# A change to a kernel

A Trainium2 kernel in Tile for eight cores. Each change is traced through the code before it is run; then its result is given, and at the end why.

## The reference

~~~python
import numpy as np
import jax
import jax.numpy as jnp
def _softmax(x, axis=-1):
    return jax.nn.softmax(x, axis=axis)
def _gelu(x):
    return jax.nn.gelu(x, approximate=True)
def _silu(x):
    return jax.nn.silu(x)
def _sigmoid(x):
    return jax.nn.sigmoid(x)
def _layernorm(x, axis=-1, eps=1e-05):
    m = jnp.mean(x, axis=axis, keepdims=True)
    v = jnp.var(x, axis=axis, keepdims=True)
    return (x - m) / jnp.sqrt(v + eps)
def _scatter_add(tgt, idx, src, axis=0):
    return tgt.at[idx].add(src)
def _segment_sum(src, seg, n):
    return jax.ops.segment_sum(src, seg, n)
kernel_name = 'mk_rec_standalone_d1_rec_r8_23d28b'
def setup_float32(seed: int=0):
    np.random.seed(seed)
    _w = jnp.asarray
    def _rec_inputs():
        import jax
        import jax.numpy as jnp
        _rk = jax.random.key(0)
        r_inputs = -0.000611745 + 1.00059 * jax.random.normal(jax.random.fold_in(_rk, 1), (2048, 39, 16), jnp.float32)
        return r_inputs
    r_inputs = _rec_inputs()
    def _L0_rec_setup():
        import jax, jax.numpy as jnp
        import numpy as np
        B, M, K = (512, 39, 16)
        CIN_LAYERS = [128, 128, 128]
        key = jax.random.key(0)
        ks = jax.random.split(key, 8)
        inputs = jax.random.normal(ks[0], (B, M, K), jnp.float32)
        params = {}
        h = M
        for i, f in enumerate(CIN_LAYERS):
            params[f'W{i}'] = jax.random.normal(ks[1 + 2 * i], (h * M, f), jnp.float32) * 0.05
            params[f'b{i}'] = jnp.zeros((f,), jnp.float32)
            h = f // 2
        out_size = sum((f // 2 for f in CIN_LAYERS))
        params['W_lin'] = jax.random.normal(ks[7], (out_size, 1), jnp.float32) * 0.05
        return {'inputs': inputs, **params}
    _L0_rec_all = _L0_rec_setup()
    _L0_rec_in = {k: v for k, v in _L0_rec_all.items() if k in ('W0', 'b0', 'W1', 'b1', 'W2', 'b2', 'W_lin')}
    del _L0_rec_all
    return {'r_inputs': r_inputs, 'L0_rec_W0': _L0_rec_in['W0'], 'L0_rec_b0': _L0_rec_in['b0'], 'L0_rec_W1': _L0_rec_in['W1'], 'L0_rec_b1': _L0_rec_in['b1'], 'L0_rec_W2': _L0_rec_in['W2'], 'L0_rec_b2': _L0_rec_in['b2'], 'L0_rec_W_lin': _L0_rec_in['W_lin']}
def reference_float32(r_inputs, L0_rec_W0, L0_rec_b0, L0_rec_W1, L0_rec_b1, L0_rec_W2, L0_rec_b2, L0_rec_W_lin):
    import jax
    import jax.numpy as jnp
    def _L0_rec_ref(inputs, W0, b0, W1, b1, W2, b2, W_lin):
        import jax, jax.numpy as jnp
        import numpy as np
        B, M, K = (512, 39, 16)
        CIN_LAYERS = [128, 128, 128]
        Ws = [W0, W1, W2]
        bs = [b0, b1, b2]
        x0 = inputs
        prev = inputs
        results = []
        for i, f in enumerate(CIN_LAYERS):
            h = prev.shape[1]
            Wr = Ws[i].reshape(h, M, f)
            z = jax.nn.relu(jnp.einsum('bhk,bmk,hmf->bfk', prev, x0, Wr) + bs[i][None, :, None])
            half = f // 2
            results.append(z[:, :half])
            prev = z[:, half:]
        pooled = jnp.sum(jnp.concatenate(results, axis=1), axis=-1)
        return pooled @ W_lin
    y = _L0_rec_ref(r_inputs, L0_rec_W0, L0_rec_b0, L0_rec_W1, L0_rec_b1, L0_rec_W2, L0_rec_b2, L0_rec_W_lin)
    return y
_drawn_inputs = setup_float32
def setup_float32(seed=0):
    import zlib
    import numpy as np
    out = dict(_drawn_inputs(seed))
    spreads = {'L0_rec_b0': (0.0, 0.1), 'L0_rec_b1': (0.0, 0.1), 'L0_rec_b2': (0.0, 0.458)}
    factors = {}
    for name, (base, spread) in spreads.items():
        noise = np.random.default_rng([zlib.crc32(name.encode()), seed]).standard_normal(out[name].shape)
        drawn = base * np.exp(spread * noise) if base else spread * noise
        out[name] = jnp.asarray(drawn.astype(out[name].dtype))
    for name, factor in factors.items():
        out[name] = (out[name] * factor).astype(out[name].dtype)
    return out
def setup_inputs():
    return {k: jnp.asarray(v).astype(jnp.bfloat16) for k, v in setup_float32(0).items()}
def reference(**inputs):
    out = reference_float32(**{k: v.astype(jnp.float32) for k, v in inputs.items()})
    return jax.tree.map(lambda v: v.astype(jnp.bfloat16), out)
~~~

## The kernel

This version passes the check below.

~~~python
import ml_dtypes
import numpy as np
import concourse.bass as bass
from concourse import mybir
BF = mybir.dt.bfloat16
F32 = mybir.dt.float32
AF = mybir.ActivationFunctionType
ALU = mybir.AluOpType
ET = mybir.EngineType
NC = 8
N = 512
T = 19
R6 = 12
G = 10
def input_shard_spec():
    return {"r_inputs": (("core_a", "core_b", "hbm"), None, None)}
def _blocks():
    rows = [(0, a, divmod(40 * a, 39)) for a in range(39)]
    for d in range(1, 21):
        rows += [(d, a, divmod(40 * a + d, 39)) for a in range(38 if d < 20 else 19)]
    assert len({tuple(sorted(p)) for _, _, p in rows}) == 780 == len(rows)
    return rows
POS = (6, 0, 1, 2, 3, 4, 5)
def _constants():
    rows = _blocks()
    sums = np.zeros((128, 7, 128), np.float32)
    fold = np.zeros((128, 7, 39), np.float32)
    incid = sorted({(POS[r // 128], d) for r, (d, _, _) in enumerate(rows)})
    place = np.full((76, len(incid)), -1000.0, np.float32)
    spans = []
    for i, (pos, e) in enumerate(incid):
        t = POS.index(pos)
        for r, (d, a, (h, m)) in enumerate(rows):
            if e != d:
                continue
            if d == 0:
                both = [a] * (a < 38) + [37 + a] * (a > 0)
            else:
                both = [a, a + 19 if d == 20 else 38 + (a + d - 1) % 38]
            for k in both:
                place[k, i] = r - 128 * t
        ps = [r - 128 * t for r in range(len(rows)) if rows[r][0] == e and 0 <= r - 128 * t < 128]
        spans.append((min(ps), max(ps) + 1))
    for r, (d, a, (h, m)) in enumerate(rows):
        t, p = divmod(r, 128)
        for q in {h, m}:
            for col in (p, 64 + p) if t == 6 else (p,):
                sums[q, t, col] = sums[64 + q, t, col] = 1.0
            if h != m:
                fold[p, POS[t], q] -= 1.0
        if h == m:
            fold[p, POS[t], h] += 2.0 if h in (0, 38) else 1.0
    bf = lambda v: np.ascontiguousarray(v.reshape(v.shape[0], -1)).astype(ml_dtypes.bfloat16)
    count = np.tile(np.arange(128, dtype=np.float32), (76, 1))
    place = np.concatenate([bf(count), place.view(ml_dtypes.bfloat16)], 1)
    fold = np.pad(fold.reshape(128, -1), [(0, 0), (0, 89)])
    return incid, spans, bf(np.eye(128, dtype=np.float32)), bf(sums), bf(fold), place
def kernel(tc, ins, outs):
    nc = tc.nc
    x, out = ins["r_inputs"], outs[0]
    W0, W1, W2 = (ins[f"L0_rec_W{i}"] for i in range(3))
    b0, b1, b2 = (ins[f"L0_rec_b{i}"] for i in range(3))
    wlin = ins["L0_rec_W_lin"]
    incid, spans, ident_np, sums_np, fold_np, place_np = _constants()
    ident_d = nc.inline_tensor(ident_np, name="c_ident")
    sums_d = nc.inline_tensor(sums_np, name="c_sums")
    fold_d = nc.inline_tensor(fold_np, name="c_fold")
    place_d = nc.inline_tensor(place_np, name="c_place")
    NI = len(incid)
    xd = nc.dram_tensor("xd", [40, 4 * N], BF)
    xe = nc.dram_tensor("xe", [40 * 16, 256], BF)
    xe_c = xe[:, :].rearrange("(m k) b -> m (k b)", k=16)
    with (
        tc.tile_pool(name="const", bufs=1) as cp,
        tc.tile_pool(name="bx", bufs=3) as bp,
        tc.tile_pool(name="prod", bufs=5) as pp,
        tc.tile_pool(name="sq", bufs=2) as sp,
        tc.tile_pool(name="act", bufs=3) as ap,
        tc.tile_pool(name="pz", bufs=3, space=bass.MemoryType.PSUM) as pz,
        tc.tile_pool(name="ps", bufs=2, space=bass.MemoryType.PSUM) as ps,
        tc.tile_pool(name="py", bufs=1, space=bass.MemoryType.PSUM) as py,
        tc.manual_schedule(engines={ET.PE, ET.Activation, ET.DVE, ET.SP, ET.Pool}),
    ):
        zero = cp.tile([128, N], BF, name="zero")
        xn = cp.tile([128, 2, 1024], BF, name="xn")
        ident = cp.tile([128, 128], BF, name="ident")
        sums = cp.tile([128, 7, 128], BF, name="sums")
        fold = cp.tile([128, 7 * 39 + 89], BF, name="fold")
        sym = cp.tile([76, NI, 128], BF, name="sym")
        place = cp.tile([76, 128 + 2 * NI], BF, name="place")
        wn = cp.tile([76, 21, 128], BF, name="wn")
        w1 = cp.tile([128, T + 1, 128], BF, name="w1")
        w2 = cp.tile([128, T, 64], BF, name="w2")
        w2m = cp.tile([128, 128], BF, name="w2m")
        bias_b = cp.tile([128, 3], BF, name="bias_b")
        bias = cp.tile([128, 3], F32, name="bias")
        wl = cp.tile([128, 2, 32], BF, name="wl")
        xT = cp.tile([128, NC, N], BF, name="xT")
        junk = cp.tile([128, 1], F32, name="junk")
        ones = cp.tile([128, 1], BF, name="ones")
        def w0_rows(first, step):
            return bass.AP(tensor=W0[:, :].tensor, offset=W0[:, :].offset + first * 128,
                           ap=[[40 * 128, 38], [step * 128, 21], [1, 128]])
        xv = lambda bt: x[bt * 128:(bt + 1) * 128].rearrange("b m k -> b (m k)")
        flat = lambda v: v.rearrange("p t f -> p (t f)")
        nc.sync.dma_start(out=place[:], in_=place_d[:, :])
        nc.scalar.dma_start(out=xn[:, 0, 0:624], in_=xv(0))
        nc.sync.dma_start(out=ident[:], in_=ident_d[:, :])
        nc.sync.dma_start(out=xn[:, 1, 0:624], in_=xv(1))
        nc.sync.dma_start(out=flat(sums[0:39]), in_=sums_d[0:39])
        nc.sync.dma_start(out=flat(sums[64:103]), in_=sums_d[0:39])
        nc.sync.dma_start(out=wn[0:38], in_=w0_rows(0, 1))
        nc.sync.dma_start(out=wn[38:76], in_=w0_rows(40, -1))
        nc.sync.dma_start(out=fold[:], in_=fold_d[:, :])
        nc.gpsimd.memset(sym[:, 0:12], 0.0)
        nc.vector.memset(zero[:], 0.0)
        nc.vector.memset(xn[:, :, 624:1024], 0.0)
        nc.vector.memset(wl[:], 0.0)
        nc.vector.memset(ones[:], 1.0)
        nc.vector.memset(w2m[:], 0.0)
        nc.vector.memset(sym[:, 12:NI], 0.0)
        where = place[:, 128:128 + 2 * NI].bitcast(F32)
        def place_sym(g):
            for i, (t, d) in enumerate(incid):
                if t // 4 == g:
                    lo, hi = spans[i]
                    for base in (0, 64) if t == POS[6] else (0,):
                        nc.vector.tensor_scalar(out=sym[:, i, base + lo:base + hi], in0=place[:, lo:hi],
                                                scalar1=where[:, i:i + 1], scalar2=None, op0=ALU.is_equal)
        place_sym(0)
        place_sym(1)
        nc.scalar.activation(junk[:], zero[:, 0:1], AF.Square)
        col = lambda v, a, n: v[a:a + n].unsqueeze(1)
        nc.gpsimd.dma_start(out=bias_b[:, 0:1], in_=col(b0, 0, 128))
        nc.gpsimd.dma_start(out=bias_b[:, 1:2], in_=col(b1, 0, 128))
        nc.gpsimd.dma_start(out=wl[:, 0, 0:1], in_=wlin[0:128])
        for half in range(2):
            r = slice(64 * half, 64 * half + 64)
            nc.gpsimd.dma_start(out=bias_b[r, 2:3], in_=col(b2, 0, 64))
            nc.gpsimd.dma_start(out=wl[r, 1, 0:1], in_=wlin[128:192])
        def warm_up(n):
            warm = py.tile([128, N], F32, name="warm", tag="z2")
            for i in range(n):
                nc.tensor.matmul(warm[:], zero[:, 0:128], zero[:], start=True, stop=True)
        warm_up(7)
        bx, bm = {}, {}
        def bx_tile(c):
            if c not in bx:
                bx[c] = bp.tile([128, T, N], BF, name="b")
            return bx[c]
        def load_b(c, spans=((0, 5), (5, 10), (10, 15), (15, 19))):
            b = bx_tile(c)
            for lo, hi in spans:
                for half in range(2):
                    src = (xd if c < 4 else xe_c)[half * 20 + lo:half * 20 + hi, c * N:(c + 1) * N]
                    nc.sync.dma_start(out=b[half * 64:(half + 1) * 64, lo:hi],
                                      in_=src.unsqueeze(0).to_broadcast([64, hi - lo, N]))
        def load_m(j):
            bm[j] = bp.tile([128, N], BF, name="bm", bufs=2)
            for i in range(2):
                c = 2 * j + i
                src = (xd if c < 4 else xe_c)[19:20, c * N:(c + 1) * N].to_broadcast([64, N])
                nc.sync.dma_start(out=bm[j][64 * i:64 * i + 64], in_=src)
        def spread(out, c, cols):
            for i in range(4):
                k, bt = divmod(c * 4 + i, 2)
                xk = xn[:, bt].rearrange("p (m k) -> p k m", k=16)[:, k]
                for half in range(2):
                    nc.tensor.matmul(out[half * 64:half * 64 + 64, i * 128:(i + 1) * 128], cols(xk, half), ident[:],
                                     is_transpose=True, start=True, stop=True, tile_position=(0, 64 * half))
        def make_b(c, t, n, pool, tag, eng):
            b = bx_tile(c)
            s = pool.tile([128, 2, N], BF, name="mb", tag=tag)
            for i in range(n):
                spread(s[:, i], c, lambda xk, half: xk[:, 20 * half + t + i:20 * half + t + i + 1].to_broadcast([128, 64]))
            if eng is nc.vector:
                nc.vector.tensor_copy(out=b[:, t:t + n], in_=s[:, 0:n])
            else:
                nc.scalar.activation(b[:, t:t + n], s[:, 0:n], AF.Copy)
        def transpose(c, n, pool, tag):
            pt = pool.tile([128, n, N], BF, name="pt", tag=tag)
            for i in range(n):
                spread(pt[:, i], c + i, lambda xk, half: xk)
            nc.scalar.activation(xT[:, c:c + n], pt[:], AF.Copy)
        xe_s = cp.tile([128, 5, 256], BF, name="xe_s")
        def transpose_all():
            pa = pz.tile([128, 4, 256], BF, name="pa", tag="z")
            pb = py.tile([128, 1, 256], BF, name="pb", tag="z2")
            for i in range(5):
                for bt in range(2):
                    out = (pa if i < 4 else pb)[:, i % 4, bt * 128:(bt + 1) * 128]
                    nc.tensor.matmul(out, xn[:, bt, i * 128:(i + 1) * 128], ident[:],
                                     is_transpose=True, start=True, stop=True)
            nc.scalar.activation(xe_s[:, 0:4], pa[:], AF.Copy)
            nc.scalar.activation(xe_s[:, 4:5], pb[:], AF.Copy)
        def load_xt(c, n):
            for half in range(2):
                nc.sync.dma_start(out=xT[64 * half:64 * half + 40, c:c + n].rearrange("p c n -> p (c n)"),
                                  in_=xe_c[:, c * N:(c + n) * N])
        def store_xd(c, n):
            nc.sync.dma_start(out=xd[:, c * N:(c + n) * N], in_=xT[0:40, c:c + n].rearrange("p c n -> p (c n)"))
        sq = {}
        def sums_burst(parts):
            for i0 in range(0, len(parts), 2):
                s = ps.tile([128, 2, N], F32, name="s", tag="s")
                for i, (c, t) in enumerate(parts[i0:i0 + 2]):
                    nc.tensor.matmul(s[:, i], sums[64 * i:64 * i + 39, t], xT[64 * i:64 * i + 39, c],
                                     start=True, stop=True, tile_position=(64 * i, 0))
                c, t = parts[i0]
                if c not in sq:
                    sq[c] = sp.tile([128, 6, N], BF, name="sq")
                nc.scalar.activation(sq[c][:, t:t + 2], s[:], AF.Square)
        def sums_last(j):
            s = py.tile([128, N], F32, name="sl", tag="z2")
            for i in range(2):
                nc.tensor.matmul(s[64 * i:64 * i + 64], sums[64 * i:64 * i + 39, 6, 0:64],
                                 xT[64 * i:64 * i + 39, 2 * j + i], start=True, stop=True,
                                 tile_position=(64 * i, 64 * i))
            sq["last", j] = sp.tile([128, N], BF, name="sq6")
            nc.scalar.activation(sq["last", j][:], s[:], AF.Square)
        sf = [cp.tile([128, N], F32, name=f"sf{i}") for i in range(2)]
        for v in sf:
            nc.gpsimd.memset(v[:], 0.0)
        def gather_last(pairs):
            for h, op in ((7, ALU.bypass), (27, ALU.add)):
                for j in pairs:
                    for i in range(2):
                        c = 2 * j + i
                        nc.gpsimd.dma_start(out=sf[j % 2][64 * i:64 * i + R6], accum_op=op,
                                            in_=xe_c[h:h + R6, c * N:(c + 1) * N])
        def sums_part(j, part):
            a, b = 2 * j, 2 * j + 1
            if b < NC:
                tiles = [(c, t) for c in (a, b) for t in range(6)]
                sums_burst(tiles[4 * part:4 * part + 4])
                if part == 2 and j == 1:
                    sums_last(j)
                elif part == 2:
                    sq["last", j] = sp.tile([128, N], BF, name="sq6")
                    nc.scalar.activation(sq["last", j][:], sf[j % 2][:], AF.Square)
        wh = cp.tile([128, 7, 128], BF, name="wh")
        st = {}
        def evict_prev(z, layer, fast=False):
            a = ap.tile([128, N], BF, name=f"a{layer}")
            bcol = bias[:, layer:layer + 1]
            nc.scalar.activation(a[64:128], z[64:128], AF.Relu, bias=bcol[64:128])
            if fast:
                nc.vector.tensor_copy(out=a[0:64], in_=a[64:128])
            else:
                nc.scalar.activation(a[0:64], z[64:128], AF.Relu, bias=bcol[64:128])
            return a
        def evict_out(z, layer, r01):
            nc.scalar.activation(r01[64 * layer:64 * layer + 64], z[0:64], AF.Relu, bias=bias[0:64, layer:layer + 1])
        def evict(z, layer, r01):
            a = evict_prev(z, layer)
            evict_out(z, layer, r01)
            return a
        L0 = (1, 2, 3, 4, 5, 0)
        def l0_six(c, order=L0, z=None):
            first = z is None
            if first:
                z = pz.tile([128, N], F32, name="z", tag="z")
            for n, t in enumerate(order):
                nc.tensor.matmul(z[:], wh[:, POS[t]], sq[c][:, t], start=first and n == 0, stop=False)
            return z
        def l0_last(c, z, stop=True):
            i = c % 2
            nc.tensor.matmul(z[:], wh[64 * i:64 * i + 64, POS[6]], sq["last", c // 2][64 * i:64 * i + 64],
                             start=False, stop=stop, tile_position=(64 * i, 0))
        def r01_tile():
            return ap.tile([128, N], BF, name="r01", bufs=NC)
        def l0_out(c, z):
            r01 = r01_tile()
            st[c] = (evict(z, 0, r01), r01)
        W1v = W1[:, :].rearrange("(h m) f -> h m f", m=39)
        W2v = W2[:, :].rearrange("(h m) f -> h m f", m=39)
        transpose(0, 1, pz, "z")
        store_xd(0, 1)
        transpose(1, 1, pz, "z")
        nc.sync.dma_start(out=w1[0:64], in_=W1v[:, 0:20])
        nc.sync.dma_start(out=w1[64:128, 0:19], in_=W1v[:, 20:39])
        nc.sync.dma_start(out=w1[64:128, 19], in_=W1v[:, 19])
        store_xd(1, 1)
        sums_burst([(0, 0), (0, 1), (0, 2), (0, 3)])
        make_b(0, 0, 2, pz, "z", nc.vector)
        load_b(0, [(2, 5), (5, 10), (10, 15), (15, 19)])
        load_m(0)
        load_b(1)
        nc.vector.tensor_copy(out=bias[:], in_=bias_b[:])
        pw = [pz.tile([128, 4, 128], F32, name="pw", tag="z") for _ in range(2)]
        def symmetrize(g):
            for i, (t, d) in enumerate(incid):
                if t // 4 == g:
                    nc.tensor.matmul(pw[g][:, t % 4], sym[:, i], wn[:, d], start=i == 0 or incid[i - 1][0] != t,
                                     stop=i == NI - 1 or incid[i + 1][0] != t)
            n = 4 - g
            nc.vector.tensor_scalar(out=wh[:, 4 * g:4 * g + n], in0=pw[g][:, 0:n], scalar1=0.5, scalar2=None,
                                    op0=ALU.mult)
        symmetrize(0)
        sums_burst([(0, 4), (0, 5)])
        sums_last(0)
        symmetrize(1)
        sums_burst([(1, 0), (1, 1)])
        z = l0_six(0, (1, 2, 3))
        pf = py.tile([128, 128], F32, name="pf", tag="z2")
        for t in range(7):
            nc.tensor.matmul(pf[:], fold[:, 39 * t:39 * t + 128], wh[:, t], start=t == 0, stop=t == 6)
        nc.vector.tensor_copy(out=wh[0:39, POS[0]], in_=pf[0:39])
        sums_burst([(1, 2), (1, 3)])
        l0_last(0, z, False)
        l0_six(0, (4, 5), z)
        nc.tensor.matmul(z[:], wh[:, POS[0]], sq[0][:, 0], start=False, stop=True)
        a00, r00 = evict_prev(z, 0, True), r01_tile()
        st[0] = (a00, r00)
        sums_burst([(1, 4), (1, 5)])
        def products(a, b, lo, n):
            p = pp.tile([128, G, N], BF, name="p")
            nc.vector.tensor_tensor(out=p[:, 0:n], in0=b[:, lo:lo + n],
                                    in1=a[:].unsqueeze(1).to_broadcast([128, n, N]), op=ALU.mult)
            return [(p, i) for i in range(n)]
        def mm1(z, p, lo, n, first, last):
            for i in range(n):
                q, k = p[lo + i]
                nc.tensor.matmul(z[:], w1[:, lo + i], q[:, k], start=first and i == 0, stop=last and i == n - 1)
        def shared(prev):
            am = ap.tile([128, N], BF, name="am")
            for i in range(2):
                r = slice(64 * i, 64 * i + 64)
                nc.gpsimd.dma_start(out=am[r], in_=prev[i][r])
            return am
        def product_m(j, am):
            p = pp.tile([128, N], BF, name="pm", bufs=2)
            nc.vector.tensor_tensor(out=p[:], in0=bm[j][:], in1=am[:], op=ALU.mult)
            return p
        def mm1_m(z, i, p, first, last):
            r = slice(64 * i, 64 * i + 64)
            nc.tensor.matmul(z[:], w1[r, T], p[r], start=first, stop=last, tile_position=(64 * i, 0))
        def layer1(j, between):
            c0, c1 = 2 * j, 2 * j + 1
            am = shared((st[c0][0], st[c1][0]))
            if j == 1:
                gather_last((2, 3))
            zs = [pz.tile([128, N], F32, name="z", tag="z") for _ in range(2)]
            p = products(st[c0][0], bx[c0], 0, 10) + products(st[c0][0], bx[c0], 10, 9)
            pm = product_m(j, am)
            mm1(zs[0], p, 0, T, True, False)
            mm1_m(zs[0], 0, pm, False, True)
            mm1_m(zs[1], 1, pm, True, False)
            a0 = evict(zs[0], 1, st[c0][1])
            between()
            p = products(st[c1][0], bx[c1], 0, 10) + products(st[c1][0], bx[c1], 10, 9)
            mm1(zs[1], p, 0, T, False, True)
            return a0, evict(zs[1], 1, st[c1][1])
        def layer0(j):
            zs = [l0_six(c) for c in (2 * j, 2 * j + 1)]
            for i, z in enumerate(zs):
                l0_last(2 * j + i, z)
            prev = [evict_prev(z, 0) for z in zs]
            for i, z in enumerate(zs):
                st[2 * j + i] = (prev[i], r01_tile())
                evict_out(z, 0, st[2 * j + i][1])
        def layer1_start():
            a0, r0 = st[0]
            zc = pz.tile([128, N], F32, name="z", tag="z")
            z1 = l0_six(1, (1, 0, 2, 3))
            pt = py.tile([128, 2, N], BF, name="pt", tag="z2")
            spread(pt[:, 0], 2, lambda xk, half: xk)
            l0_six(1, (4, 5), z1)
            l0_last(1, z1)
            a1, r1 = evict_prev(z1, 0), r01_tile()
            evict_out(z, 0, r0)
            evict_out(z1, 0, r1)
            for lo, n in ((0, 5), (5, 5), (10, 5), (15, 4)):
                p = [None] * lo + products(a0, bx[0], lo, n)
                mm1(zc, p, lo, n, lo == 0, False)
                if lo == 0:
                    spread(pt[:, 1], 3, lambda xk, half: xk)
                    nc.scalar.activation(xT[:, 2:4], pt[:], AF.Copy)
                    store_xd(2, 2)
            pm = pp.tile([128, N], BF, name="pm", bufs=2)
            nc.vector.tensor_tensor(out=pm[0:64], in0=bm[0][0:64], in1=a0[0:64], op=ALU.mult)
            mm1_m(zc, 0, pm, False, True)
            st[1] = (a1, r1)
            out0 = evict_prev(zc, 1)
            evict_out(zc, 1, r0)
            nc.sync.dma_start(out=w2[0:64], in_=W2v[:, 0:19, 0:64])
            nc.sync.dma_start(out=w2[64:128], in_=W2v[:, 20:39, 0:64])
            for half in range(2):
                r = slice(64 * half, 64 * half + 64)
                nc.sync.dma_start(out=w2m[r, r], in_=W2v[:, 19, 0:64])
            zd = pz.tile([128, N], F32, name="z", tag="z")
            mm1(zd, products(a1, bx[1], 0, 5), 0, 5, True, False)
            nc.vector.tensor_tensor(out=pm[64:128], in0=bm[0][64:128], in1=a1[64:128], op=ALU.mult)
            mm1_m(zd, 1, pm, False, False)
            sums_part(1, 0)
            mm1(zd, [None] * 5 + products(a1, bx[1], 5, 5), 5, 5, False, False)
            transpose_all()
            load_b(2, [(0, 5)])
            nc.sync.dma_start(out=xe[:, :].rearrange("(i p) b -> p i b", p=128), in_=xe_s[:])
            load_b(2, [(5, 10)])
            load_xt(4, 2)
            load_b(2, [(10, 15), (15, 19)])
            sums_part(1, 1)
            pa = products(out0, bx[0], 0, 5)
            for lo, n in ((10, 5), (15, 4)):
                p = [None] * lo + products(a1, bx[1], lo, n)
                mm1(zd, p, lo, n, False, lo == 15)
            prev = evict_prev(zd, 1)
            pa += products(out0, bx[0], 5, 7) + products(out0, bx[0], 12, 7)
            sums_part(1, 2)
            evict_out(zd, 1, r1)
            return pa, out0, prev
        def layer2(z2, pa, pb, lo, hi, stop=False):
            for t in range(lo, hi):
                for i, p in enumerate((pa, pb)):
                    q, n = p[t]
                    nc.tensor.matmul(z2[64 * i:64 * i + 64], w2[:, t], q[:, n], start=t == 0,
                                     stop=stop and t == T - 1, tile_position=(0, 64 * i))
        def layer2_out(z2):
            r2 = ap.tile([128, N], BF, name="r2", bufs=NC // 2)
            nc.scalar.activation(r2[:], z2[:], AF.Relu, bias=bias[:, 2:3])
            return r2
        def z2_tile():
            return py.tile([128, N], F32, name="z2", tag="z2")
        pooled = []
        for j in range(NC // 2):
            c0, c1 = 2 * j, 2 * j + 1
            last = j + 1 == NC // 2
            def between():
                sums_part(j + 1, 2)
                if not last:
                    load_b(c0 + 2)
            if j == 0:
                pa, a0, a1 = layer1_start()
            else:
                a0, a1 = layer1(j, between)
                pa = products(a0, bx[c0], 0, 10) + products(a0, bx[c0], 10, 9)
            am = shared((a0, a1))
            pooled += [(st[c0][1], 0), (st[c1][1], 0)]
            if not last:
                layer0(j + 1)
                load_m(j + 1)
                load_b(c1 + 2)
                if j == 0:
                    load_xt(6, 2)
                sums_part(j + 2, 0)
                pb = products(a1, bx[c1], 0, 10) + products(a1, bx[c1], 10, 9)
                pm = product_m(j, am)
                z2 = z2_tile()
                layer2(z2, pa, pb, 0, T)
                sums_part(j + 2, 1)
                nc.tensor.matmul(z2[:], w2m[:], pm[:], start=False, stop=True)
                pooled.append((layer2_out(z2), 1))
        y4 = ps.tile([128, 256], F32, name="y4", tag="s")
        pieces = [(r, w, k) for r, w in pooled for k in range(2)]
        for i, (r, w, k) in enumerate(pieces):
            g = i % 4
            nc.tensor.matmul(y4[32 * g:32 * g + 32], wl[:, w], r[:, k * 256:(k + 1) * 256],
                             start=i < 4, stop=i >= len(pieces) - 4, tile_position=(0, 32 * g))
        ysum = cp.tile([128, 256], BF, name="ysum")
        ylow = cp.tile([128, 256], BF, name="ylow")
        nc.scalar.activation(ysum[:], y4[:], AF.Copy)
        pb = []
        warm_up(4)
        z2 = z2_tile()
        for lo, n in ((0, 2), (2, 3), (5, 4), (9, 4), (13, 3), (16, 2), (18, 1)):
            pb += products(a1, bx[c1], lo, n)
            layer2(z2, pa, pb, lo, lo + n, True)
            if lo == 9:
                pm = product_m(j, am)
                nc.tensor.matmul(z2[:], w2m[:], pm[:], start=False, stop=False)
        nc.vector.tensor_tensor(out=ylow[:], in0=y4[:], in1=ysum[:], op=ALU.subtract)
        r2 = layer2_out(z2)
        yps = ps.tile([1, 256], F32, name="yps", tag="s")
        nc.tensor.matmul(yps[:], ones[:], ysum[:], start=True, stop=False)
        nc.tensor.matmul(yps[:], ones[:], ylow[:], start=False, stop=False)
        for k in range(2):
            nc.tensor.matmul(yps[:], wl[:, 1, 0:1], r2[:, k * 256:(k + 1) * 256], start=False, stop=k == 1)
        y = cp.tile([1, 256], BF, name="y")
        nc.scalar.activation(y[:], yps[:], AF.Copy)
        every = cp.tile([1, 8, 256], BF, name="every")
        with tc.collective(replica_groups=[list(range(8))], shared_outs=[every[:]], sems=1) as cc:
            (recv,) = cc.sems
            cc.remote_dma_broadcast_einops(every[:], y[:], remote_sem=recv, repeat="R p f -> S p R f")
            cc.wait_inc(recv, 16, acquire=[every[:]])
        nc.sync.dma_start(out=out[:, :].rearrange("(o r f) u -> o r (f u)", o=1, r=8), in_=every[:])
~~~

## The check

Each version is built for the chip and then run in the instruction-level simulator with its race detector on. The run must end, and the outputs must be finite and agree with the reference within bounds. A version can fail by a data race, a semaphore race, a deadlock, NaN or inf, wrong values, a read of memory that it has not written, or a refusal by the build. The simulator fills memory that was never written with NaN and refuses most reads of bytes that still belong to an earlier tile. Tile gives a tile its slot at its first write; tiles of one tag take their slots in the order in which the code first writes them, while other ready work may be reordered; a deadlock over slots is found when the kernel is built.

## Change 1, to the kernel above

~~~diff
--- before.py
+++ after.py
@@ -11,7 +11,8 @@
 N = 512
 T = 19
 R6 = 12
-G = 10
+G = 8
+Q = 3
 def input_shard_spec():
     return {"r_inputs": (("core_a", "core_b", "hbm"), None, None)}
 def _blocks():
@@ -221,13 +222,12 @@
         sf = [cp.tile([128, N], F32, name=f"sf{i}") for i in range(2)]
         for v in sf:
             nc.gpsimd.memset(v[:], 0.0)
-        def gather_last(pairs):
-            for h, op in ((7, ALU.bypass), (27, ALU.add)):
-                for j in pairs:
-                    for i in range(2):
-                        c = 2 * j + i
-                        nc.gpsimd.dma_start(out=sf[j % 2][64 * i:64 * i + R6], accum_op=op,
-                                            in_=xe_c[h:h + R6, c * N:(c + 1) * N])
+        def gather_last(pairs, h, op):
+            for j in pairs:
+                for i in range(2):
+                    c = 2 * j + i
+                    nc.gpsimd.dma_start(out=sf[j % 2][64 * i:64 * i + R6], accum_op=op,
+                                        in_=xe_c[h:h + R6, c * N:(c + 1) * N])
         def sums_part(j, part):
             a, b = 2 * j, 2 * j + 1
             if b < NC:
@@ -318,6 +318,14 @@
             nc.vector.tensor_tensor(out=p[:, 0:n], in0=b[:, lo:lo + n],
                                     in1=a[:].unsqueeze(1).to_broadcast([128, n, N]), op=ALU.mult)
             return [(p, i) for i in range(n)]
+        def products_pool(a, b):
+            q = pp.tile([128, Q, N], BF, name="q", bufs=3)
+            for i in range(Q):
+                nc.gpsimd.tensor_tensor(out=q[:, i], in0=b[:, T - Q + i], in1=a[:], op=ALU.mult)
+            return [(q, i) for i in range(Q)]
+        def products_all(a, b):
+            q = products_pool(a, b)
+            return products(a, b, 0, G) + products(a, b, G, T - Q - G) + q
         def mm1(z, p, lo, n, first, last):
             for i in range(n):
                 q, k = p[lo + i]
@@ -338,19 +346,21 @@
         def layer1(j, between):
             c0, c1 = 2 * j, 2 * j + 1
             am = shared((st[c0][0], st[c1][0]))
-            if j == 1:
-                gather_last((2, 3))
             zs = [pz.tile([128, N], F32, name="z", tag="z") for _ in range(2)]
-            p = products(st[c0][0], bx[c0], 0, 10) + products(st[c0][0], bx[c0], 10, 9)
+            p = products_all(st[c0][0], bx[c0])
             pm = product_m(j, am)
             mm1(zs[0], p, 0, T, True, False)
             mm1_m(zs[0], 0, pm, False, True)
             mm1_m(zs[1], 1, pm, True, False)
             a0 = evict(zs[0], 1, st[c0][1])
             between()
-            p = products(st[c1][0], bx[c1], 0, 10) + products(st[c1][0], bx[c1], 10, 9)
+            p = products_all(st[c1][0], bx[c1])
             mm1(zs[1], p, 0, T, False, True)
-            return a0, evict(zs[1], 1, st[c1][1])
+            if c1 < NC - 1:
+                return a0, evict(zs[1], 1, st[c1][1])
+            a1 = ap.tile([128, N], BF, name="a1")
+            nc.scalar.activation(a1[64:128], zs[1][64:128], AF.Relu, bias=bias[64:128, 1:2])
+            return a0, (a1, zs[1])
         def layer0(j):
             zs = [l0_six(c) for c in (2 * j, 2 * j + 1)]
             for i, z in enumerate(zs):
@@ -410,12 +420,12 @@
             sums_part(1, 2)
             evict_out(zd, 1, r1)
             return pa, out0, prev
-        def layer2(z2, pa, pb, lo, hi, stop=False):
+        def layer2(z2, pa, pb, lo, hi, stop=None):
             for t in range(lo, hi):
                 for i, p in enumerate((pa, pb)):
                     q, n = p[t]
                     nc.tensor.matmul(z2[64 * i:64 * i + 64], w2[:, t], q[:, n], start=t == 0,
-                                     stop=stop and t == T - 1, tile_position=(0, 64 * i))
+                                     stop=t + 1 == stop, tile_position=(0, 64 * i))
         def layer2_out(z2):
             r2 = ap.tile([128, N], BF, name="r2", bufs=NC // 2)
             nc.scalar.activation(r2[:], z2[:], AF.Relu, bias=bias[:, 2:3])
@@ -434,7 +444,14 @@
                 pa, a0, a1 = layer1_start()
             else:
                 a0, a1 = layer1(j, between)
-                pa = products(a0, bx[c0], 0, 10) + products(a0, bx[c0], 10, 9)
+                pa = products_all(a0, bx[c0])
+            if last:
+                a1, z = a1
+                nc.vector.tensor_scalar(out=a1[0:64], in0=z[64:128], scalar1=bias[64:128, 1:2], scalar2=0.0,
+                                        op0=ALU.add, op1=ALU.max)
+                evict_out(z, 1, st[c1][1])
+            if j == 0:
+                gather_last((2, 3), 7, ALU.bypass)
             am = shared((a0, a1))
             pooled += [(st[c0][1], 0), (st[c1][1], 0)]
             if not last:
@@ -444,7 +461,9 @@
                 if j == 0:
                     load_xt(6, 2)
                 sums_part(j + 2, 0)
-                pb = products(a1, bx[c1], 0, 10) + products(a1, bx[c1], 10, 9)
+                pb = products_all(a1, bx[c1])
+                if j == 0:
+                    gather_last((2, 3), 27, ALU.add)
                 pm = product_m(j, am)
                 z2 = z2_tile()
                 layer2(z2, pa, pb, 0, T)
@@ -452,6 +471,7 @@
                 nc.tensor.matmul(z2[:], w2m[:], pm[:], start=False, stop=True)
                 pooled.append((layer2_out(z2), 1))
         y4 = ps.tile([128, 256], F32, name="y4", tag="s")
+        r01_end, _ = pooled.pop()
         pieces = [(r, w, k) for r, w in pooled for k in range(2)]
         for i, (r, w, k) in enumerate(pieces):
             g = i % 4
@@ -460,20 +480,29 @@
         ysum = cp.tile([128, 256], BF, name="ysum")
         ylow = cp.tile([128, 256], BF, name="ylow")
         nc.scalar.activation(ysum[:], y4[:], AF.Copy)
-        pb = []
-        warm_up(4)
         z2 = z2_tile()
-        for lo, n in ((0, 2), (2, 3), (5, 4), (9, 4), (13, 3), (16, 2), (18, 1)):
-            pb += products(a1, bx[c1], lo, n)
-            layer2(z2, pa, pb, lo, lo + n, True)
+        pq = dict(zip(range(T - Q, T), products_pool(a1, bx[c1])))
+        for lo, n in ((0, 2), (2, 3), (5, 4), (9, 3), (12, 2), (14, 1), (15, 1)):
+            pq.update(zip(range(lo, lo + n), products(a1, bx[c1], lo, n)))
+            if lo == 15:
+                layer2(z2, pa, pq, T - 1, T)
+            layer2(z2, pa, pq, lo, lo + n, T - Q)
             if lo == 9:
                 pm = product_m(j, am)
                 nc.tensor.matmul(z2[:], w2m[:], pm[:], start=False, stop=False)
-        nc.vector.tensor_tensor(out=ylow[:], in0=y4[:], in1=ysum[:], op=ALU.subtract)
-        r2 = layer2_out(z2)
-        yps = ps.tile([1, 256], F32, name="yps", tag="s")
-        nc.tensor.matmul(yps[:], ones[:], ysum[:], start=True, stop=False)
-        nc.tensor.matmul(yps[:], ones[:], ylow[:], start=False, stop=False)
+                layer2(z2, pa, pq, T - 3, T - 2)
+                nc.vector.tensor_tensor(out=ylow[:], in0=y4[:], in1=ysum[:], op=ALU.subtract)
+            if lo == 12:
+                layer2(z2, pa, pq, T - 2, T - 1)
+                yps = ps.tile([1, 256], F32, name="yps", tag="s")
+                for k in range(2):
+                    nc.tensor.matmul(yps[:], wl[:, 0, 0:1], r01_end[:, k * 256:(k + 1) * 256], start=k == 0, stop=False)
+                nc.tensor.matmul(yps[:], ones[:], ysum[:], start=False, stop=False)
+                nc.tensor.matmul(yps[:], ones[:], ylow[:], start=False, stop=False)
+        r2 = ap.tile([128, N], BF, name="r2", bufs=NC // 2)
+        nc.scalar.activation(r2[:, 0:256], z2[:, 0:256], AF.Relu, bias=bias[:, 2:3])
+        nc.vector.tensor_scalar(out=r2[:, 256:N], in0=z2[:, 256:N], scalar1=bias[:, 2:3], scalar2=0.0,
+                                op0=ALU.add, op1=ALU.max)
         for k in range(2):
             nc.tensor.matmul(yps[:], wl[:, 1, 0:1], r2[:, k * 256:(k + 1) * 256], start=False, stop=k == 1)
         y = cp.tile([1, 256], BF, name="y")
~~~

### Trace

1. The hunks, in order.
 - `G = 8`, `Q = 3`: tag "p" shrinks from [128,10,512] to [128,8,512] bf16.
 - `gather_last` takes `h, op`, so its bypass and add halves become separate calls on `sf`.
 - `products_pool`/`products_all`: new tag "q", bufs=3, [128,3,512], written by Pool.
 - `layer1`: gather removed, products via `products_all`; for c1 = 7 it returns `(a1, zs[1])` with only `a1[64:128]` written.
 - `layer2`: `stop` becomes a tile index.
 - Main loop: DVE writes `a1[0:64]` for the last pair; gathers placed at j = 0; `pb` via `products_all`.
 - Tail: `r01_end` popped, `warm_up(4)` gone, new `pq` order, `yps` opened earlier, `r2` evicted by two engines.

2. Shapes of the products. With T=19, Q=3, G=8, `products(a, b, 0, G)` gives t 0..7, `products(a, b, G, T - Q - G)` gives lo=8, n=8, so t 8..15, and q holds t 16..18. The list has 19 entries in t order, as `mm1` and `layer2` index it. Does another caller exceed 8? `layer1_start` uses n of 5, 4 and 7; the tail at most 4. All fit.

3. Space. "p" drops by 5 × 2 KiB = 10 KiB per partition; "q" adds 3 × 3 KiB = 9 KiB. `a1` and `r2` reuse names already in `ap`, and r2 is written 4 times against bufs 4. Net shrinkage. PSUM: z 3 banks, s 2 × 2 banks, z2 1 bank; eight, unchanged.

4. Legality of the Pool multiply. `nc.gpsimd.tensor_tensor(out=q[:, i], in0=b[:, T - Q + i], in1=a[:], op=ALU.mult)` has only SBUF bf16 operands of [128,512]. The Trainium skill's PSUM page bars GpSimd from PSUM alone. Are b[:,16..18] written? `load_b` ends with span (15,19) for both halves, and both halves of `a` precede it: `evict_prev` writes them, or, for c=7, Act's [64:128] and the DVE [0:64] line.

5. Slots of "q". Writes: q1 at j=0 (pb); q2, q3 (layer1), q4 (pa), q5 (pb) at j=1; q6..q9 at j=2; q10, q11, q12 at j=3 and q13 in the tail. q4 needs q1, read by `layer2` of j=0, earlier in the code. q5 needs q2, read by `mm1(zs[0]...)`. q7 needs q4, read by `layer2` of j=1. q13 needs q10, read by the c0 `mm1` of j=3. Every release precedes its claimant in code order, so engines kept in code order form no cycle here.

6. Slots of "p", 5 of them. j=0 keeps its old counts: three pa tiles are held while the a1 tiles at lo 10 and 15 are freed by `mm1`, leaving room for two pb tiles. Later pairs still make two tiles per call. In j=3: A,B (c0), C,D (c1), E and then F (pa, after `mm1` frees A). The tail has seven tiles with E,F held: (0,2),(2,3),(5,4) take B, C, D's slots; (9,3) needs (0,2) finished, and `layer2(z2, pa, pq, lo, lo + n, T - Q)` has read it. No hold-up.

7. The gathers. Bypass is called at j=0 after `layer1_start`, whose `xe` store is already issued: `nc.sync.dma_start(out=xe[:, :]...`. Pairs 2 and 3 map to sf[0] and sf[1]; the earlier writer is the memset. The add comes after `pb = products_all(a1, bx[c1])` at j=0. Can a reader run before the add? `sums_part(2, 2)` is in `between()` of j=1 and `sums_part(3, 2)` in that of j=2; `sums_part(1, 2)` uses `sums_last`. All readers come after both calls, and the add depends on the bypass through the same sf bytes, so Tile supplies the wait that the DMA page asks for on accumulation.

8. Could Pool's in-order queue close a cycle? At j=0 it carries bypass, `shared`, q1, add. Bypass waits on SP's xe store, which waits on `xe_s` from Act; SP's preceding `load_b(2, [(0, 5)])` uses the third bx slot and the xd store from SP. None waits on Pool work that follows. `load_b(3)` waits for bx[0]'s last reader, pa, on DVE and earlier. For j≥1, `load_b(5)` waits for bx[2], read by pa's DVE and Pool parts, both earlier.

9. The split return. `if c1 < NC - 1` is false only for c1=7, exactly where `last` runs `a1, z = a1`, ahead of `shared((a0, a1))`. Assigning `z` in the kernel could disturb the closure in `layer1_start`, which uses `evict_out(z, 0, r0)`, but that call happened at j=0. The z bank stays claimed until `evict_out(z, 1, st[c1][1])`; no further "z" tile is written.

10. The DVE eviction: in0 `z[64:128]` in PSUM, scalar `bias[64:128, 1:2]` fp32 SBUF, out `a1[0:64]` bf16 SBUF. One PSUM tensor input; pointer scalars do not count. Add then max with 0.0 equals Relu with bias. Moving 64..127 down to 0..63 is a move `evict_prev(..., True)` already makes on DVE.

11. Bank conflict question: Act reads `z[64:128]`, then DVE reads the same bank and quadrants; likewise `r2` is read from z2 by Act in columns 0..255 and DVE in 256..511. The PSUM page says read against read collides too. Tile orders any same-bank pair of two engines within a tensor, so these run in turn.

12. Tail coverage. Chunks: 0-1, 2-4, 5-8, 9-11, 12-13, 14, 15. Pool parts: t=16 after lo=9, t=17 at lo=12, t=18 at lo=15 before t=15. All 19 once. start only at t=0, for partition halves in separate quadrants. stop: `t + 1 == stop` with 16 fires at t=15, the final z2 matmuls on both halves; other calls pass None. `w2m` adds at lo=9 with start and stop False.

13. Sums. At the end `pooled` holds r01 and r2 for j=0..2 (9 entries) plus st[6], st[7]; pop yields `(st[7][1], 0)`, so `wl[:, 0, 0:1]` is its weight. Ten remain, 20 pieces: start for i<4, stop for i≥16, each group five matmuls. `yps` starts at k==0 with r01_end, adds k=1, ysum, ylow, then r2 twice, stop on the last. Nothing is lost or doubled. `ylow` is written at lo=9, read at lo=12. `yps` takes the second "s" slot while y4 sits in the other, so separate banks.

14. PE at lo=12 waits for `r01_end` (Act), `ysum` and `ylow`; DVE reaches ylow after (9,3) and pm, neither of which needs later PE work. pm needs `am`, two Pool DMAs issued before q13. `r2` halves are each written before their k matmul. Removing `warm_up(4)` takes away only a z2 tile that nobody read.

15. Weighing: no fault found. The riskiest new access is the pair of reads of z2 by Act and DVE in one bank, closed by Tile's same-bank ordering; next the sf gathers, closed by both calls standing at j=0. The forecast is that the version passes.

Verdict before the run: it passes the check (chance of passing: 86 in 100).

### Result

The version passed the check.

## Why change 1 passed

A near version gave wrong values:

~~~text
AssertionError: relative error 8.789509e-02 > 2e-2
assert 0.08789509028278158 < 0.02
~~~

From that version to this one (the hunks that bear on the fault; 4 others are left out):

~~~diff
--- before.py
+++ after.py
@@ -442,6 +446,11 @@
                 a0, a1 = layer1(j, between)
                 pa = products_all(a0, bx[c0])
-            if j < 2:
-                gather_last((2, 3), 7 + 20 * j, ALU.add if j else ALU.bypass)
+            if last:
+                a1, z = a1
+                nc.vector.tensor_scalar(out=a1[0:64], in0=z[64:128], scalar1=bias[64:128, 1:2], scalar2=0.0,
+                                        op0=ALU.add, op1=ALU.max)
+                evict_out(z, 1, st[c1][1])
+            if j == 0:
+                gather_last((2, 3), 7, ALU.bypass)
             am = shared((a0, a1))
             pooled += [(st[c0][1], 0), (st[c1][1], 0)]
@@ -454,4 +463,6 @@
                 sums_part(j + 2, 0)
                 pb = products_all(a1, bx[c1])
+                if j == 0:
+                    gather_last((2, 3), 27, ALU.add)
                 pm = product_m(j, am)
                 z2 = z2_tile()
~~~

The change splits `gather_last` into a bypass call and an add call, and the second could have landed too late. `sums_part(j, 2)` squares `sf[j % 2]` as it stands. Its first reader is `sums_part(2, 2)`, called from `between()` inside `layer1` at j = 1. The passing version makes both calls at j = 0: the bypass with 7 after `layer1_start`, and `gather_last((2, 3), 27, ALU.add)` after `pb`. Both come before that reader in code order, so Tile makes the Square wait for both.

The near version had `gather_last((2, 3), 7 + 20 * j, ALU.add if j else ALU.bypass)` under `if j < 2`, after the layer-1 call. At j = 1 the add is therefore written after `layer1(1)` has already read `sf[0]`. Tile keeps code order between conflicting accesses, so the read is ordered ahead of the add: there is no race, only stale data. Chunks 4 and 5 square the rows from 7 without the rows from 27. Pair 3 is read at j = 2, after the add, and is right. That fits a finite result with "relative error 8.789509e-02 > 2e-2"; the message itself names no buffer.

The rule, from the code and Tile's dependency tracking, is that a reader gets only the writes coded before it.

On a chip. No chip run of this version is shown, and a pass in the simulator leaves that open.

The trace in hindsight. Step 7 decided it: it asked "Can a reader run before the add?" and closed it by placing `sums_part(2, 2)` in `between()` of j = 1, after both calls. That is exactly what the near version breaks.

Step 8 says "For j≥1, `load_b(5)` waits for bx[2]". `load_b(5)` runs only at j = 1; at j = 2 the call is `load_b(7)`, which with three slots waits for bx[4]. Its conclusion stands.

The pass settles, for the simulator, the slot orders of steps 5 and 6, the Pool order of step 8, the shared-bank reads of step 11 and the sums of steps 12 and 13. Step 15 put the z2 reads above the gathers; the near run shows the gathers were the place that broke.

To carry over. When a fill followed by an accumulate is split into two calls and moved, find the first reader of each buffer, including readers inside callbacks such as `between()`, and check that both calls stand before it in code order. Automatic dependency tracking preserves a misplaced order rather than reporting it.
